# A change to a kernel

A Trainium2 kernel in Tile for eight cores. Each change is traced through the code before it is run; then its result is given, and at the end why.

## The inputs

From the reference program:

~~~python
kernel_name = 'mk_flamingo_gated_d1_seqx_r2_1c6727'
~~~

The reference program's inputs, by name, type and shape, before any split over the cores:

~~~text
x: bfloat16 [4, 1024, 512]
ctx_1024: bfloat16 [4, 64, 512]
g_xattn: bfloat16 [1]
g_ffn: bfloat16 [1]
L0_xattn_w_q: bfloat16 [512, 1024]
L0_xattn_w_k: bfloat16 [512, 1024]
L0_xattn_w_v: bfloat16 [512, 1024]
L0_xattn_w_o: bfloat16 [1024, 512]
L0_ffn_w_gate: bfloat16 [1536, 512]
L0_ffn_w_up: bfloat16 [1536, 512]
L0_ffn_w_down: bfloat16 [512, 1536]
~~~

## The kernel

This version passes the check below. Lines that stand in the diff are not repeated here, as marked.

~~~python
import numpy as np
import concourse.bass as bass
import concourse.tile as tile
from concourse import mybir
from concourse.libnrt import PhysicalAddress, get_dma_mask_from_physical, logical_to_physical_core_id
F32 = mybir.dt.float32
BF = mybir.dt.bfloat16
I16 = mybir.dt.int16
U16 = mybir.dt.uint16
ALU = mybir.AluOpType
AX = mybir.AxisListType
ACTF = mybir.ActivationFunctionType
RG = [list(range(8))]
ALL = ("core_a", "core_b", "hbm")
QMAX = 32767.0
def input_shard_spec():
    return {
        "x": (("core_a", "core_b"), "hbm", None),
        "ctx_1024": (("core_a", "core_b"), None, None),
        "L0_ffn_w_gate": (ALL, None),
        "L0_ffn_w_up": (ALL, None),
        "L0_ffn_w_down": (ALL, None),
    }
def kernel(tc, ins, outs):
    nc = tc.nc
    out = outs[0]
    x, ctx = ins["x"], ins["ctx_1024"]
    V, S, G, P = nc.vector, nc.scalar, nc.gpsimd, nc.tensor
    causal = np.zeros((2, 128, 64), np.float32)
    for q in range(128):
        for k in range(64):
            if k > q:
# ... lines 33 to 39 stand in the diff
            return sb.tile(shape, dt, name=name)
        def TA(shape, dt, name):
            return sa.tile(shape, dt, name=name)
        def PS(shape, dt=F32):
            return pp.tile(shape, dt, name="ps", tag="ps")
        x_sb = TA([128, 4, 512], BF, "x_sb")
        ctx_sb = TA([64, 512], BF, "ctx_sb")
        wq_sb = TA([128, 4, 1024], BF, "wq_sb")
        wk_sb = TA([128, 4, 1024], BF, "wk_sb")
        wv_sb = TA([128, 4, 1024], BF, "wv_sb")
        wo_sb = TA([128, 8, 512], BF, "wo_sb")
        wg_sb = TA([96, 2, 512], BF, "wg_sb")
        wu_sb = TA([96, 2, 512], BF, "wu_sb")
        wd_sb = TA([128, 768], BF, "wd_sb")
        gg = T([128, 2], BF, "gg")
        cm = TA([128, 64], F32, "cm")
        xr = x[0].rearrange("(t p) d -> p t d", p=128)
        nc.sync.dma_start(out=x_sb[:, 0:2], in_=xr[:, 0:2])
        nc.scalar.dma_start(out=x_sb[:, 2:4], in_=xr[:, 2:4])
        nc.sync.dma_start(out=ctx_sb[:], in_=ctx[0])
        def load_half(w_sb, nm, h):
            nc.sync.dma_start(out=w_sb[:, :, 512 * h:512 * h + 512],
                              in_=ins[nm][:, 512 * h:512 * h + 512].rearrange("(t p) c -> p t c", p=128))
        load_half(wk_sb, "L0_xattn_w_k", 0)
        load_half(wq_sb, "L0_xattn_w_q", 0)
        nc.sync.dma_start(out=wg_sb[:], in_=ins["L0_ffn_w_gate"][:, :].rearrange("(t p) c -> p t c", p=96))
        nc.sync.dma_start(out=wu_sb[:], in_=ins["L0_ffn_w_up"][:, :].rearrange("(t p) c -> p t c", p=96))
        nc.sync.dma_start(out=cm[:], in_=causal_d[bass.ds(pid % 2, 1), :, :].rearrange("o p k -> (o p) k"))
        load_half(wq_sb, "L0_xattn_w_q", 1)
        load_half(wk_sb, "L0_xattn_w_k", 1)
        nc.sync.dma_start(out=wd_sb[:], in_=ins["L0_ffn_w_down"][:, :].rearrange("r (h c) -> (r h) c", h=2))
        nc.sync.dma_start(out=wv_sb[:], in_=ins["L0_xattn_w_v"][:, :].rearrange("(t p) c -> p t c", p=128))
# ... lines 72 to 102 stand in the diff
            inc = cc.remote_dma_broadcast_einops(dst, src, remote_sem=sem, **kw)
# ... lines 104 to 109 stand in the diff
        def rstd(rs, var):
            n = var.shape[-1]
            V.tensor_scalar(out=rs, in0=var, scalar1=1e-5, scalar2=None, op0=ALU.add)
            G.tensor_tensor(out=rs, in0=rs, in1=mhalf[:].to_broadcast([128, n]), op=ALU.pow)
        shared = [gurecv[:], drecv[:]] + [a[:] for a in arrecv]
        with tc.collective(replica_groups=RG, shared_outs=shared, sems=7) as cc:
            sems.extend(cc.sems)
            xn = TA([128, 4, 512], BF, "xn")
            xT = TA([128, 4, 512], BF, "xT")
            ctxT = TA([128, 4, 64], BF, "ctxT")
            pt = PS([128, 4, 64], BF)
            for k in range(4):
                P.transpose(pt[:, k, :], ctx_sb[:, k * 128:(k + 1) * 128], idb[:64, :64])
# ... lines 123 to 137 stand in the diff
                    P.transpose(pt[:, k, :], xn[:, t, k * 128:(k + 1) * 128], idb[:])
                S.copy(out=xT[:, :, t * 128:(t + 1) * 128], in_=pt[:])
            qT = TA([128, 8, 512], BF, "qT")
            def kv_half(h, w_sb, dst, scale):
                pk = PS([128, 4, 64])
                for j in range(4):
                    r = 4 * h + j
                    for k in range(4):
                        P.matmul(pk[:, j, :], lhsT=w_sb[:, k, r * 128:(r + 1) * 128], rhs=ctxT[:, k, :],
                                 start=(k == 0), stop=(k == 3))
                for u in range(2):
                    s = slice(64 * u, 64 * u + 64)
                    V.tensor_scalar(out=dst[s, 4 * h:4 * h + 4, s], in0=pk[s], scalar1=scale, scalar2=None,
                                    op0=ALU.mult)
            def q_tile(r):
                pq = PS([128, 512])
                for k in range(4):
                    P.matmul(pq[:], lhsT=wq_sb[:, k, r * 128:(r + 1) * 128], rhs=xT[:, k, :],
                             start=(k == 0), stop=(k == 3))
                S.copy(out=qT[:, r, :], in_=pq[:])
            cmb = TA([128, 64], BF, "cmb")
            x2 = T([128, 4, 512], F32, "x2")
            xl = T([128, 4, 512], F32, "xl")
            m1 = T([128, 4], F32, "m1")
            vp = TA([128, 8, 512], BF, "vp")
            PTs, mxs, pns, pvs = {}, {}, {}, {}
            units = [(0, 0), (1, 0), (0, 1), (1, 1), (2, 0), (2, 1), (3, 0), (3, 1)]
            def scores(u, mx):
                t, n = units[u]
                sc = PS([128, 8, 64])
                if t == 0:
                    P.matmul(sc[:], lhsT=id100[:], rhs=cmb[:].unsqueeze(1).to_broadcast([128, 8, 64]),
                             start=True, stop=False)
                if mx is not None:
                    P.matmul(sc[:], lhsT=idn[:], rhs=mx[:].unsqueeze(2).to_broadcast([128, 8, 64]),
                             start=(t > 0), stop=False)
                for j in range(4):
                    r = 4 * n + j
                    P.matmul(sc[:, 2 * j:2 * j + 2, :], lhsT=qT[:, r, t * 128:(t + 1) * 128], rhs=kbd[:, r, :],
                             start=(j == 0 and t > 0 and mx is None), stop=(j == 3))
                return sc
            def st_a(u):
                sc = scores(u, None)
                if u < 4:
                    mxs[u] = TA([128, 8], BF, f"mx{u}")
                    V.tensor_reduce(out=mxs[u][:], in_=sc[:], op=ALU.max, axis=AX.X)
                else:
                    mx = TA([128, 8], F32, f"mx{u}")
                    V.tensor_reduce(out=mx[:], in_=sc[:], op=ALU.max, axis=AX.X)
                    mxs[u] = sa.tile([128, 8, 64], F32, name="df", tag="df", bufs=2)
                    V.tensor_tensor(out=mxs[u][:], in0=sc[:], in1=mx[:].unsqueeze(2).to_broadcast([128, 8, 64]),
                                    op=ALU.subtract)
            def st_b(u):
                sc = scores(u, mxs[u]) if u < 4 else mxs[u]
                pe = sa.tile([128, 8, 64], BF, name="pe", tag="pe", bufs=4)
                S.activation(out=pe[:], in_=sc[:], func=ACTF.Exp)
                sm = TA([128, 8], F32, f"sm{u}")
                V.tensor_reduce(out=sm[:], in_=pe[:], op=ALU.add, axis=AX.X)
                V.reciprocal(out=sm[:], in_=sm[:])
                pn = sa.tile([128, 8, 64], BF, name="pn", tag="pn", bufs=4)
                (G if u < 7 else V).tensor_tensor(out=pn[:], in0=pe[:], in1=sm[:].unsqueeze(2).to_broadcast([128, 8, 64]), op=ALU.mult)
                pns[u] = pn
            def st_t(u):
                ptr = PS([128, 4, 128], BF)
                for j in range(4):
                    P.transpose(ptr[:, j, :], pns[u][:, 2 * j:2 * j + 2, :].rearrange("p h k -> p (h k)"), idb[:])
                PT = TA([128, 4, 128], BF, f"PT{u}")
                S.copy(out=PT[:], in_=ptr[:])
                PTs[units[u]] = PT
            def pv(t):
                po = PS([128, 512])
                P.matmul(po[:], lhsT=idb[:], rhs=x_sb[:, t, :], start=True, stop=False)
                for r in range(8):
                    P.matmul(po[:], lhsT=PTs[t, r // 4][:, r % 4, :], rhs=vp[:, r, :], start=False, stop=(r == 7))
                st = T([128, 6], F32, f"st2{t}")
                mv = T([128, 2], F32, f"mv2{t}")
                rs = T([128, 1], F32, f"rs2{t}")
                V.bn_stats(out=st[:], in_=po[:])
                V.bn_aggr(out=mv[:], in_=st[:])
                rstd(rs[:], mv[:, 1:2])
                nb = T([128, 1], F32, f"nb{t}")
                if t < 3:
                    V.tensor_scalar(out=nb[:], in0=mv[:, 0:1], scalar1=-1.0, scalar2=None, op0=ALU.mult)
                    G.tensor_tensor(out=nb[:], in0=nb[:], in1=rs[:], op=ALU.mult)
                pvs[t] = po, mv, rs, nb
            def pv_out(t):
                po, mv, rs, nb = pvs[t]
                if t < 3:
                    S.activation(out=xl[:, t, :], in_=po[:], func=ACTF.Identity, scale=rs[:], bias=nb[:])
                else:
                    V.tensor_scalar(out=xl[:, t, :], in0=po[:], scalar1=mv[:, 0:1], scalar2=rs[:],
                                    op0=ALU.subtract, op1=ALU.mult)
                S.copy(out=x2[:, t, :], in_=po[:])
            def xl_max(t):
                V.tensor_reduce(out=m1[:, t:t + 1], in_=xl[:, t, :], op=ALU.max, axis=AX.X, apply_absolute_value=True)
            wgq = TA([96, 2, 512], BF, "wgq")
            wuq = TA([96, 2, 512], BF, "wuq")
            wdq = TA([128, 768], BF, "wdq")
            def dequant(dst, src, np_, n, nm):
                nb = n // 32
                s3 = src.rearrange("p (b e) -> p b e", e=32)
                mx = TA([np_, nb], F32, nm + "mx")
                V.tensor_reduce(out=mx[:], in_=s3, op=ALU.max, axis=AX.X, apply_absolute_value=True)
                sc = TA([np_, nb], F32, nm + "sc")
                V.tensor_scalar(out=sc[:], in0=mx[:], scalar1=1.0 / 7.0, scalar2=1e-12, op0=ALU.mult, op1=ALU.max)
                rc = TA([np_, nb], F32, nm + "rc")
                V.reciprocal(out=rc[:], in_=sc[:])
                wi = TA([np_, nb, 32], I16, nm + "wi")
                V.tensor_tensor(out=wi[:], in0=s3, in1=rc[:].unsqueeze(2).to_broadcast([np_, nb, 32]), op=ALU.mult)
                return lambda: G.tensor_tensor(out=dst.rearrange("p (b e) -> p b e", e=32), in0=wi[:],
                                               in1=sc[:].unsqueeze(2).to_broadcast([np_, nb, 32]), op=ALU.mult)
            def gu_transpose(w, wqq):
                pt = PS([128, 4, 192], BF)
                for k in range(4):
                    for t in range(2):
                        P.transpose(pt[:, k, t * 96:(t + 1) * 96], wqq[:, t, k * 128:(k + 1) * 128], idb[:96, :96])
                S.copy(out=gusrc[:, :, w].rearrange("p c k -> p k c"), in_=pt[:])
            def v_proj(r):
                pa = PS([128, 512])
                P.matmul(pa[:], lhsT=vbd[:, r, :], rhs=wo_sb[:, r, :], start=True, stop=True)
                S.activation(out=vp[:, r, :], in_=pa[:], func=ACTF.Copy, scale=tg[:, 0:1])
            x_transpose(0)
            x_transpose(1)
            kv_half(0, wk_sb, kbd, 0.125)
            x_transpose(2)
            x_transpose(3)
            for r in range(4):
                q_tile(r)
            V.tensor_copy(out=cmb[:], in_=cm[:])
            gd = dequant(wgq[:].rearrange("p t c -> p (t c)"), wg_sb[:].rearrange("p t c -> p (t c)"), 96, 1024, "dg")
            gd()
# ... lines 269 to 274 stand in the diff
            st_b(0)
            q_tile(6)
            q_tile(7)
            kv_half(1, wk_sb, kbd, 0.125)
# ... lines 279 to 308 stand in the diff
            S.copy(out=dsrc[:].rearrange("q (h c) r -> q h c r", h=2),
# ... lines 310 to 329 stand in the diff
            xl_max(2)
# ... lines 331 to 336 stand in the diff
                return sf.tile(shape, dt, name=name)
# ... lines 338 to 344 stand in the diff
            def allmax_post(i, mq, mult):
                g = T([128, 1], F32, f"arg{i}")
                V.tensor_reduce(out=g[:], in_=arrecv[i][:].rearrange("p r q -> p q r"), op=ALU.max, axis=AX.X)
                s = T([128, 1], F32, f"scl{i}")
                r = T([128, 1], F32, f"rcl{i}")
                V.tensor_scalar(out=s[:], in0=g[:], scalar1=mq, scalar2=1e-12, op0=ALU.mult, op1=ALU.max)
                V.reciprocal(out=r[:], in_=s[:])
                if mult is not None:
                    V.tensor_scalar(out=r[:], in0=r[:], scalar1=mult, scalar2=None, op0=ALU.mult)
                return s, r
            def scaled(nm, src, k):
                o = T([128, 1], F32, nm)
# ... lines 357 to 382 stand in the diff
            mg = T([128, 12], F32, "mg")
# ... lines 384 to 498 stand in the diff
                S.activation(out=oi[:, 0:6], in_=of[:, 0:6, ts], func=ACTF.Copy, scale=r4[:, 0:1])
# ... lines 500 to 526 stand in the diff
                base = arm.logical - me
# ... lines 528 to 542 stand in the diff
~~~

## The check

Each version is built for the chip and then run in the instruction-level simulator with its race detector on. The run must end, and the outputs must be finite and agree with the reference within bounds. A version can fail by a data race, a semaphore race, a deadlock, NaN or inf, wrong values, a read of memory that it has not written, or a refusal by the build. The simulator fills memory that was never written with NaN and refuses most reads of bytes that still belong to an earlier tile. Tile gives a tile its slot at its first write; tiles of one tag take their slots in the order in which the code first writes them, while other ready work may be reordered; a deadlock over slots is found when the kernel is built.

## Change 1, to the kernel above

~~~diff
--- before.py
+++ after.py
@@ -33,7 +33,9 @@
                 causal[0, q, k] = -100.0
     causal_d = nc.inline_tensor(causal, name="causal_tab")
     pid = nc.sync.partition_id()
-    with tc.sbuf_pool(name="sb", bufs=1) as sb, tc.psum_pool(name="ps", bufs=8) as pp:
+    with tc.sbuf_pool(name="sb", bufs=1) as sb:
+        poolPA = tc.psum_pool(name="ps", bufs=8)
+        pp = poolPA.__enter__()
         poolA = tc.sbuf_pool(name="sba", bufs=1)
         sa = poolA.__enter__()
         def T(shape, dt, name):
@@ -72,31 +74,12 @@
         nc.sync.dma_start(out=wo_sb[:], in_=ins["L0_xattn_w_o"][:, :].rearrange("(t p) c -> p t c", p=128))
         nc.sync.dma_start(out=gg[:, 0:1], in_=ins["g_xattn"][:].partition_broadcast(128))
         nc.sync.dma_start(out=gg[:, 1:2], in_=ins["g_ffn"][:].partition_broadcast(128))
-        warm = TA([128, 512], BF, "warm")
-        V.memset(warm[:], 0.0)
-        idf = T([128, 128], F32, "idf")
-        idb = T([128, 128], BF, "idb")
-        idn = T([128, 128], BF, "idn")
-        id100 = T([128, 128], BF, "id100")
-        G.memset(idf[:], 0.0)
-        G.affine_select(out=idf[:], in_=idf[:], compare_op=ALU.not_equal, fill=1.0, base=0,
-                        pattern=[[-1, 128]], channel_multiplier=1)
-        V.tensor_copy(out=idb[:], in_=idf[:])
-        V.tensor_scalar(out=idn[:], in0=idf[:], scalar1=-1.0, scalar2=None, op0=ALU.mult)
-        V.tensor_scalar(out=id100[:], in0=idf[:], scalar1=100.0, scalar2=None, op0=ALU.mult)
-        mhalf = T([128, 1], F32, "mhalf")
-        V.memset(mhalf[:], -0.5)
-        kbd = TA([128, 8, 128], BF, "kbd")
-        vbd = TA([128, 8, 128], BF, "vbd")
-        V.memset(kbd[:], 0.0)
-        G.memset(vbd[:], 0.0)
         gusrc = TA([128, 192, 2, 4], BF, "gusrc")
         dsrc = TA([128, 12, 64], BF, "dsrc")
         gurecv = T([128, 8, 192, 2, 4], BF, "gurecv")
         drecv = T([128, 8, 12, 64], BF, "drecv")
         armax = [T([128, 1], F32, f"armax{i}") for i in range(5)]
         arrecv = [T([128, 8, 1], F32, f"arrecv{i}") for i in range(5)]
-        yb = [T([128, 512], BF, f"yb{t}") for t in range(4)]
         sems = []
         def send(cc, dst, src, **kw):
             sem = sems.pop(0)
@@ -104,6 +87,24 @@
             cc.wait_inc(sem, inc, acquire=[dst])
         man = tc.manual_schedule()
         man.__enter__()
+        warm = TA([128, 512], BF, "warm")
+        V.memset(warm[:], 0.0)
+        idf = T([128, 128], F32, "idf")
+        idb = T([128, 128], BF, "idb")
+        idn = T([128, 128], BF, "idn")
+        id100 = T([128, 128], BF, "id100")
+        mhalf = T([128, 1], F32, "mhalf")
+        kbd = TA([128, 8, 128], BF, "kbd")
+        vbd = TA([128, 8, 128], BF, "vbd")
+        G.memset(idf[:], 0.0)
+        G.affine_select(out=idf[:], in_=idf[:], compare_op=ALU.not_equal, fill=1.0, base=0,
+                        pattern=[[-1, 128]], channel_multiplier=1)
+        V.memset(mhalf[:], -0.5)
+        V.memset(kbd[:], 0.0)
+        V.tensor_copy(out=idb[:], in_=idf[:])
+        V.tensor_scalar(out=idn[:], in0=idf[:], scalar1=-1.0, scalar2=None, op0=ALU.mult)
+        V.tensor_scalar(out=id100[:], in0=idf[:], scalar1=100.0, scalar2=None, op0=ALU.mult)
+        G.memset(vbd[:], 0.0)
         pw = PS([128, 512])
         for i in range(14):
             P.matmul(pw[:], lhsT=warm[:, 0:128], rhs=warm[:], start=True, stop=True)
@@ -123,15 +124,20 @@
             S.copy(out=ctxT[:], in_=pt[:])
             mv1 = T([128, 4, 2], F32, "mv1")
             rs1 = T([128, 4], F32, "rs1")
-            for q in range(2):
+            def stats1(q):
                 for t in (2 * q, 2 * q + 1):
                     st = T([128, 6], F32, f"st1{t}")
                     V.bn_stats(out=st[:], in_=x_sb[:, t, :])
                     V.bn_aggr(out=mv1[:, t, :], in_=st[:])
                 rstd(rs1[:, 2 * q:2 * q + 2], mv1[:, 2 * q:2 * q + 2, 1])
-            for t in range(4):
-                V.tensor_scalar(out=xn[:, t, :], in0=x_sb[:, t, :], scalar1=mv1[:, t, 0:1], scalar2=rs1[:, t:t + 1],
-                                op0=ALU.subtract, op1=ALU.mult)
+            def normal1(q):
+                for t in (2 * q, 2 * q + 1):
+                    V.tensor_scalar(out=xn[:, t, :], in0=x_sb[:, t, :], scalar1=mv1[:, t, 0:1],
+                                    scalar2=rs1[:, t:t + 1], op0=ALU.subtract, op1=ALU.mult)
+            stats1(0)
+            stats1(1)
+            normal1(0)
+            normal1(1)
             def x_transpose(t):
                 pt = PS([128, 4, 128], BF)
                 for k in range(4):
@@ -269,6 +275,8 @@
             ud = dequant(wuq[:].rearrange("p t c -> p (t c)"), wu_sb[:].rearrange("p t c -> p (t c)"), 96, 1024, "du")
             ud()
             st_a(0)
+            dd = dequant(wdq[:], wd_sb[:], 128, 768, "dd")
+            dd()
             q_tile(4)
             q_tile(5)
             st_a(1)
@@ -279,30 +287,16 @@
             st_b(1)
             st_a(2)
             gu_transpose(0, wgq)
+            st_t(0)
+            st_a(3)
+            st_b(2)
             gu_transpose(1, wuq)
-            st_t(0)
             send(cc, gurecv[:].rearrange("p r c w t -> p r (c w t)"), gusrc[:].rearrange("p c w t -> p (c w t)"),
                  repeat="R p f -> S p R f")
+            st_t(1)
             kv_half(0, wv_sb, vbd, 1.0)
-            st_a(3)
-            st_b(2)
-            st_t(1)
-            dd = dequant(wdq[:], wd_sb[:], 128, 768, "dd")
-            kv_half(1, wv_sb, vbd, 1.0)
-            tg = T([128, 2], F32, "tg")
-            S.activation(out=tg[:], in_=gg[:], func=ACTF.Tanh)
-            dd()
             st_a(4)
             st_b(3)
-            for r in range(4):
-                v_proj(r)
-            st_t(2)
-            st_a(5)
-            st_b(4)
-            for r in range(4, 8):
-                v_proj(r)
-            st_t(3)
-            pv(0)
             pt = PS([128, 6, 128], BF)
             for c in range(6):
                 P.transpose(pt[:, c, :], wdq[:, c * 128:(c + 1) * 128], idb[:])
@@ -310,20 +304,36 @@
                    in_=pt[:].rearrange("q c (r h) -> q h c r", h=2))
             send(cc, drecv[:].rearrange("p r t c -> p r (t c)"), dsrc[:].rearrange("p t c -> p (t c)"),
                  repeat="R p f -> S p R f")
+            tg = T([128, 2], F32, "tg")
+            S.activation(out=tg[:], in_=gg[:], func=ACTF.Tanh)
+            kv_half(1, wv_sb, vbd, 1.0)
+            st_t(2)
+            v_proj(0)
+            st_a(5)
+            st_b(4)
+            v_proj(1)
+            v_proj(2)
+            st_t(3)
+            v_proj(3)
             st_a(6)
             st_b(5)
+            v_proj(4)
+            v_proj(5)
             st_t(4)
-            pv_out(0)
-            xl_max(0)
-            pv(1)
+            v_proj(6)
+            v_proj(7)
+            pv(0)
             st_a(7)
             st_b(6)
             st_t(5)
+            pv_out(0)
+            pv(1)
+            xl_max(0)
+            st_b(7)
+            st_t(6)
             pv_out(1)
+            pv(2)
             xl_max(1)
-            st_b(7)
-            pv(2)
-            st_t(6)
             st_t(7)
             pv_out(2)
             pv(3)
@@ -331,6 +341,13 @@
             pv_out(3)
             xl_max(3)
             poolA.__exit__(None, None, None)
+            poolPA.__exit__(None, None, None)
+            poolPF = tc.psum_pool(name="psf", bufs=1, reuse_waits="tile")
+            pf = poolPF.__enter__()
+            def PB(shape, dt=F32):
+                return pf.tile(shape, dt, name="pb", tag="pb", bufs=3)
+            def P1(shape, dt=F32):
+                return pf.tile(shape, dt, name="p1", tag="p1", bufs=2)
             poolF = tc.sbuf_pool(name="sbf", bufs=1, reuse_waits="tile")
             sf = poolF.__enter__()
             def TF(shape, dt, name):
@@ -338,7 +355,7 @@
             def allmax_pre(i, src):
                 a = T([128, 1], F32, f"arl{i}")
                 V.tensor_reduce(out=a[:], in_=src, op=ALU.max, axis=AX.X)
-                pm = PS([128, 128])
+                pm = P1([128, 128])
                 P.transpose(pm[:], a[:].to_broadcast([128, 128]), idf[:])
                 V.tensor_reduce(out=armax[i][:], in_=pm[:], op=ALU.max, axis=AX.X)
                 send(cc, arrecv[i][:], armax[i][:], repeat="R p f -> S p R f")
@@ -357,26 +374,28 @@
                 V.tensor_scalar(out=o[:], in0=src, scalar1=k, scalar2=None, op0=ALU.mult)
                 return o
             def keep_warm(n):
-                pw = PS([128, 512])
+                pw = P1([128, 512])
                 for _ in range(n):
                     P.matmul(pw[:], lhsT=idb[:], rhs=gurecv[:, 0, 0:64, :, :], start=True, stop=True)
             allmax_pre(0, m1[:])
             xqT = TF([128, 4, 512], BF, "xqT")
             pts = []
-            for k in range(4):
-                pt = PS([128, 512])
-                for t in range(4):
-                    P.transpose(pt[:, t * 128:(t + 1) * 128], xl[:, t, k * 128:(k + 1) * 128], idf[:])
+            for k in range(0, 4, 2):
+                pt = PB([128, 2, 512])
+                for c in range(2):
+                    for t in range(4):
+                        P.transpose(pt[:, c, t * 128:(t + 1) * 128], xl[:, t, (k + c) * 128:(k + c + 1) * 128], idf[:])
                 pts.append(pt)
             keep_warm(6)
             s1, r1 = allmax_post(0, 1.0 / QMAX, None)
-            for k in range(4):
-                xi = sf.tile([128, 512], I16, name="xi", tag="xi", bufs=2)
-                if k % 2:
-                    S.activation(out=xi[:], in_=pts[k][:], func=ACTF.Copy, scale=r1[:, 0:1])
-                else:
-                    V.tensor_scalar(out=xi[:], in0=pts[k][:], scalar1=r1[:, 0:1], scalar2=None, op0=ALU.mult)
-                V.tensor_copy(out=xqT[:, k, :], in_=xi[:])
+            xis = [sf.tile([128, 2, 512], I16, name="xi", tag="xi", bufs=2) for _ in range(2)]
+            for c in range(2):
+                S.activation(out=xis[1][:, c], in_=pts[1][:, c], func=ACTF.Copy, scale=r1[:, 0:1])
+            for c in range(2):
+                V.tensor_scalar(out=xis[0][:, c], in0=pts[0][:, c], scalar1=r1[:, 0:1], scalar2=None, op0=ALU.mult)
+                V.tensor_copy(out=xqT[:, c], in_=xis[0][:, c])
+            for c in range(2):
+                V.tensor_copy(out=xqT[:, 2 + c], in_=xis[1][:, c])
             s1q = scaled("s1q", s1[:], 1.0 / QMAX)
             Gf = TF([128, 12, 512], F32, "Gf")
             Uf = TF([128, 12, 512], F32, "Uf")
@@ -384,115 +403,141 @@
             mu = T([128, 12], F32, "mu")
             def wcols(w, k, i):
                 return gurecv[:].rearrange("p r c w k -> p (r c) w k")[:, 128 * i:128 * i + 128, w, k]
-            def proj(w, i, dst, mm):
-                pg = PS([128, 512])
-                for k in range(4):
-                    P.matmul(pg[:], lhsT=wcols(w, k, i), rhs=xqT[:, k, :], start=(k == 0), stop=(k == 3))
-                S.copy(out=dst[:, i, :], in_=pg[:])
-                V.tensor_reduce(out=mm[:, i:i + 1], in_=pg[:], op=ALU.max, axis=AX.X, apply_absolute_value=True)
+            def proj_mm(w, j, dst):
+                pg = PB([128, 2, 512])
+                for c in range(2):
+                    for k in range(4):
+                        P.matmul(pg[:, c, :], lhsT=wcols(w, k, 2 * j + c), rhs=xqT[:, k, :], start=(k == 0),
+                                 stop=(k == 3))
+                S.copy(out=dst[:, 2 * j:2 * j + 2, :], in_=pg[:])
+                return pg
+            def proj_max(j, pg, mm):
+                V.tensor_reduce(out=mm[:, j:j + 1], in_=pg[:], op=ALU.max, axis=AX.XY, apply_absolute_value=True)
+            def pair(tile_, j):
+                return tile_[:, 2 * j:2 * j + 2, :].rearrange("p a b -> p (a b)")
             uq = TF([128, 12, 512], I16, "uq")
             sgn = TF([128, 12, 512], BF, "sgn")
-            m3 = T([128, 12], F32, "m3")
-            def sign_prod(i):
-                G.tensor_tensor(out=sgn[:, i, :], in0=Gf[:, i, :], in1=Uf[:, i, :], op=ALU.mult)
-            def half_sign(i):
-                G.tensor_scalar(out=sgn[:, i, :], in0=sgn[:, i, :], scalar1=0.0, scalar2=-0.5, op0=ALU.is_ge,
-                                op1=ALU.add)
-            gqs, sgs, aqs, sqs = {}, {}, {}, {}
-            def chain_gq(i):
-                gqs[i] = sf.tile([128, 512], I16, name="gq", tag="gq", bufs=3)
-                V.tensor_scalar(out=gqs[i][:], in0=Gf[:, i, :], scalar1=r2[:, 0:1], scalar2=None, op0=ALU.mult)
-            def chain_sig(i):
-                sgs[i] = sf.tile([128, 512], F32, name="sg", tag="sg", bufs=3)
-                S.activation(out=sgs[i][:], in_=gqs[i][:], func=ACTF.Sigmoid, scale=s2[:, 0:1])
-                aqs[i] = sf.tile([128, 512], I16, name="aq", tag="aq", bufs=3)
-                S.activation(out=aqs[i][:], in_=Gf[:, i, :], func=ACTF.Abs, scale=r2[:, 0:1])
-            def chain_sq(i):
-                sqs[i] = sf.tile([128, 512], U16, name="sq", tag="sq", bufs=3)
-                V.tensor_scalar(out=sqs[i][:], in0=sgs[i][:], scalar1=65536.0, scalar2=65535.0,
+            m3 = T([128, 6], F32, "m3")
+            gqs, sgs, aqs, sqs, ups, gis = {}, {}, {}, {}, {}, {}
+            def sign_prod(j):
+                for i in (2 * j, 2 * j + 1):
+                    G.tensor_tensor(out=sgn[:, i, :], in0=Gf[:, i, :], in1=Uf[:, i, :], op=ALU.mult)
+            def up_mm(j):
+                ups[j] = proj_mm(1, j, Uf)
+                sign_prod(j)
+            def chain_gq(j):
+                gqs[j] = sf.tile([128, 1024], I16, name="gq", tag="gq", bufs=3)
+                V.tensor_scalar(out=gqs[j][:], in0=pair(Gf, j), scalar1=r2[:, 0:1], scalar2=None, op0=ALU.mult)
+            def chain_sig(j):
+                sgs[j] = sf.tile([128, 1024], F32, name="sg", tag="sg", bufs=2)
+                S.activation(out=sgs[j][:], in_=gqs[j][:], func=ACTF.Sigmoid, scale=s2[:, 0:1])
+                aqs[j] = sf.tile([128, 1024], I16, name="aq", tag="aq", bufs=2)
+                S.activation(out=aqs[j][:], in_=pair(Gf, j), func=ACTF.Abs, scale=r2[:, 0:1])
+            def chain_sq(j):
+                sqs[j] = sf.tile([128, 1024], U16, name="sq", tag="sq", bufs=2)
+                V.tensor_scalar(out=sqs[j][:], in0=sgs[j][:], scalar1=65536.0, scalar2=65535.0,
                                 op0=ALU.mult, op1=ALU.min)
-            def chain_b(i):
-                V.tensor_tensor_reduce(out=Gf[:, i, :], in0=aqs[i][:], in1=sqs[i][:], scale=1.0, scalar=0.0,
-                                       op0=ALU.mult, op1=ALU.max, accum_out=m3[:, i:i + 1])
-            def u_quant(i):
-                S.activation(out=uq[:, i, :], in_=Uf[:, i, :], func=ACTF.Abs, scale=ru[:, 0:1])
+            def chain_b(j):
+                V.tensor_tensor_reduce(out=pair(Gf, j), in0=aqs[j][:], in1=sqs[j][:], scale=1.0, scalar=0.0,
+                                       op0=ALU.mult, op1=ALU.max, accum_out=m3[:, j:j + 1])
+            def u_quant(j):
+                S.activation(out=pair(uq, j), in_=pair(Uf, j), func=ACTF.Abs, scale=ru[:, 0:1])
             sdum = T([128, 1], F32, "sdum")
             S.activation(out=sdum[:], in_=tg[:, 0:1], func=ACTF.Sigmoid)
-            for i in range(12):
-                proj(0, i, Gf, mg)
-            allmax_pre(1, mg[:])
-            nu = 0
-            def up():
-                nonlocal nu
-                if nu < 12:
-                    proj(1, nu, Uf, mu)
-                    sign_prod(nu)
-                    nu += 1
-            up()
-            up()
+            for j in range(6):
+                proj_max(j, proj_mm(0, j, Gf), mg)
+            allmax_pre(1, mg[:, 0:6])
+            up_mm(0)
             s2, r2 = allmax_post(1, s1q[:], s1[:])
-            uqn = 0
             chain_gq(0)
-            for j in range(14):
-                if j + 1 < 12:
-                    chain_gq(j + 1)
-                if j < 12:
-                    chain_sig(j)
-                if 0 <= j - 2 < 12:
-                    chain_b(j - 2)
-                up()
-                if 0 <= j - 1 < 12:
-                    chain_sq(j - 1)
-                up()
-                if j == 6:
-                    allmax_pre(2, mu[:])
-                    sg16 = scaled("sg16", s2[:], 1.0 / 65536.0)
-                    sg16q = scaled("sg16q", s2[:], 1.0 / 65536.0 / QMAX)
-                if j > 6:
-                    half_sign(j - 7)
-                if j == 9:
-                    su, ru = allmax_post(2, s1q[:], s1[:])
-                if j >= 10:
-                    u_quant(uqn)
-                    uqn += 1
+            chain_gq(1)
+            proj_max(0, ups[0], mu)
+            chain_sig(0)
+            up_mm(1)
+            up_mm(2)
+            chain_sq(0)
+            proj_max(1, ups[1], mu)
+            chain_b(0)
+            chain_gq(2)
+            proj_max(2, ups[2], mu)
+            chain_sig(1)
+            up_mm(3)
+            up_mm(4)
+            chain_sq(1)
+            proj_max(3, ups[3], mu)
+            chain_b(1)
+            chain_gq(3)
+            proj_max(4, ups[4], mu)
+            chain_sig(2)
+            up_mm(5)
+            chain_sq(2)
+            proj_max(5, ups[5], mu)
+            allmax_pre(2, mu[:, 0:6])
+            sg16 = scaled("sg16", s2[:], 1.0 / 65536.0)
+            sg16q = scaled("sg16q", s2[:], 1.0 / 65536.0 / QMAX)
+            chain_b(2)
+            chain_gq(4)
+            chain_sig(3)
+            chain_sq(3)
+            chain_b(3)
+            chain_gq(5)
+            su, ru = allmax_post(2, s1q[:], s1[:])
+            suq = scaled("suq", su[:], 1.0 / QMAX)
+            chain_sig(4)
+            u_quant(0)
+            chain_sq(4)
+            chain_b(4)
+            chain_sig(5)
+            u_quant(1)
+            chain_sq(5)
+            chain_b(5)
             allmax_pre(3, m3[:])
-            half_sign(7)
-            half_sign(8)
-            for _ in range(4):
-                u_quant(uqn)
-                uqn += 1
-            suq = scaled("suq", su[:], 1.0 / QMAX)
+            u_quant(2)
+            u_quant(3)
             s3, r3 = allmax_post(3, sg16q[:], sg16[:])
+            m4 = T([128, 6], F32, "m4")
+            of = Uf
+            def g_quant(j):
+                gis[j] = sf.tile([128, 1024], I16, name="gi", tag="gi", bufs=3)
+                if j == 4:
+                    V.tensor_scalar(out=gis[j][:], in0=pair(Gf, j), scalar1=r3[:, 0:1], scalar2=None, op0=ALU.mult)
+                else:
+                    S.activation(out=gis[j][:], in_=pair(Gf, j), func=ACTF.Copy, scale=r3[:, 0:1])
+            def o_prod(j):
+                V.tensor_tensor_reduce(out=pair(of, j), in0=gis[j][:], in1=pair(uq, j), scale=1.0, scalar=0.0,
+                                       op0=ALU.mult, op1=ALU.max, accum_out=m4[:, j:j + 1])
+            g_quant(0)
+            g_quant(1)
+            o_prod(0)
+            u_quant(4)
+            g_quant(2)
+            o_prod(1)
             s23 = T([128, 1], F32, "s23")
             s23q = T([128, 1], F32, "s23q")
-            m4 = T([128, 12], F32, "m4")
-            of = Uf
-            gis = {}
-            for i in range(13):
-                if i < 12:
-                    gis[i] = sf.tile([128, 512], I16, name="gi", tag="gi", bufs=3)
-                    S.activation(out=gis[i][:], in_=Gf[:, i, :], func=ACTF.Copy, scale=r3[:, 0:1])
-                    if uqn < 12 and i % 2 == 0:
-                        u_quant(uqn)
-                        uqn += 1
-                if i in (1, 4, 7):
-                    half_sign(9 + i // 3)
-                if i == 1:
-                    V.tensor_tensor(out=s23[:], in0=s3[:], in1=su[:], op=ALU.mult)
-                    V.tensor_tensor(out=s23q[:], in0=s3[:], in1=suq[:], op=ALU.mult)
-                if i > 0:
-                    k = i - 1
-                    V.tensor_tensor_reduce(out=of[:, k, :], in0=gis[k][:], in1=uq[:, k, :], scale=1.0, scalar=0.0,
-                                           op0=ALU.mult, op1=ALU.max, accum_out=m4[:, k:k + 1])
+            V.tensor_tensor(out=s23[:], in0=s3[:], in1=su[:], op=ALU.mult)
+            V.tensor_tensor(out=s23q[:], in0=s3[:], in1=suq[:], op=ALU.mult)
+            g_quant(4)
+            g_quant(3)
+            o_prod(2)
+            u_quant(5)
+            o_prod(3)
+            g_quant(5)
+            o_prod(4)
+            o_prod(5)
             allmax_pre(4, m4[:])
+            def sign_of(t):
+                ts = slice(t * 128, (t + 1) * 128)
+                S.activation(out=sgn[:, :, ts], in_=sgn[:, :, ts], func=ACTF.Sign)
+            sign_of(0)
             keep_warm(9)
             s4, r4 = allmax_post(4, s23q[:], s23[:])
             cf = T([128, 1], F32, "cf")
-            V.tensor_scalar(out=cf[:], in0=s4[:], scalar1=tg[:, 1:2], scalar2=2.0, op0=ALU.mult, op1=ALU.mult)
+            V.tensor_tensor(out=cf[:], in0=s4[:], in1=tg[:, 1:2], op=ALU.mult)
         oq = TF([128, 12, 512], BF, "oq")
-        yr = [TF([128, 8, 512], BF, f"yr{t}") for t in range(4)]
-        with tc.collective(replica_groups=RG, shared_outs=[a[:] for a in yr], sems=4) as cc:
-            pys = {}
+        pieces = [(0, 0, 256), (0, 256, 512), (1, 0, 512), (2, 0, 512), (3, 0, 512)]
+        yb = [TF([128, b - a], BF, f"yb{q}") for q, (_, a, b) in enumerate(pieces)]
+        yr = [TF([128, 8, b - a], BF, f"yr{q}") for q, (_, a, b) in enumerate(pieces)]
+        with tc.collective(replica_groups=RG, shared_outs=[a[:] for a in yr], sems=10) as cc:
             def o_quant(t):
                 ts = slice(t * 128, (t + 1) * 128)
                 oi = sf.tile([128, 12, 128], I16, name="oi", tag="oi", bufs=2)
@@ -500,27 +545,35 @@
                 V.tensor_scalar(out=oi[:, 6:12], in0=of[:, 6:12, ts], scalar1=r4[:, 0:1], scalar2=None, op0=ALU.mult)
                 V.tensor_tensor(out=oq[:, 6:12, ts], in0=oi[:, 6:12], in1=sgn[:, 6:12, ts], op=ALU.mult)
                 V.tensor_tensor(out=oq[:, 0:6, ts], in0=oi[:, 0:6], in1=sgn[:, 0:6, ts], op=ALU.mult)
-            def down(t):
-                py = PS([128, 8, 64])
+            pys = {}
+            def down(q):
+                t, a, b = pieces[q]
+                py = P1([128, (b - a) // 64, 64])
                 for i in (*range(6, 12), *range(6)):
-                    P.matmul(py[:], lhsT=oq[:, i, t * 128:(t + 1) * 128], rhs=drecv[:, :, i, :],
+                    P.matmul(py[:], lhsT=oq[:, i, t * 128:(t + 1) * 128], rhs=drecv[:, a // 64:b // 64, i, :],
                              start=(i == 6), stop=(i == 5))
-                pys[t] = py
-            def final(t):
-                V.scalar_tensor_tensor(out=yb[t][:], in0=pys[t][:].rearrange("p r c -> p (r c)"), scalar=cf[:, 0:1],
-                                       in1=x2[:, t, :], op0=ALU.mult, op1=ALU.add)
+                pys[q] = py
+            def final(q):
+                t, a, b = pieces[q]
+                V.scalar_tensor_tensor(out=yb[q][:], in0=pys[q][:].rearrange("p r c -> p (r c)"), scalar=cf[:, 0:1],
+                                       in1=x2[:, t, a:b], op0=ALU.mult, op1=ALU.add)
             o_quant(0)
             down(0)
+            down(1)
+            sign_of(1)
             o_quant(1)
-            down(1)
             final(0)
+            final(1)
+            down(2)
+            sign_of(2)
             o_quant(2)
-            down(2)
-            final(1)
+            final(2)
+            down(3)
+            sign_of(3)
             o_quant(3)
-            down(3)
-            final(2)
             final(3)
+            down(4)
+            final(4)
             rows = out[:, :, :].rearrange("b (h t p) d -> t p (b h) d", h=2, t=4, p=128)
             for arm in tc.SwitchCoreId([mybir.EngineType.Pool, mybir.EngineType.SP], n=512):
                 me = arm.logical % 8
@@ -528,15 +581,24 @@
                 phys = [logical_to_physical_core_id(base + r, arm.node_id_4, trn_type="TRN2") for r in range(8)]
                 to0 = [get_dma_mask_from_physical(phys[r], phys[0]) for r in range(8)]
                 root = PhysicalAddress.from_phys(phys[0])
-                for t in range(4):
-                    if me:
-                        cc.remote_dma(yr[t][:, me, :], yb[t][:], remote_sem=cc.sems[t], pid=root.pnc,
+                count = [bin(m).count("1") for m in to0]
+                if me:
+                    for q in range(5):
+                        cc.remote_dma(yr[q][:, me, :], yb[q][:], remote_sem=cc.sems[2 * q + me // 4], pid=root.pnc,
                                       routing_id=root.rid, dma_engine_mask=to0[me])
-                    else:
-                        if t == 0:
-                            cc.wait_entry_barrier(synchronizes=[yr[0][:]])
-                        cc.wait_inc(cc.sems[t], sum(bin(m).count("1") for m in to0[1:]), acquire=[yr[t][:]])
-                        nc.sync.dma_start(out=rows[t][:, 0], in_=yb[t][:])
-                        nc.sync.dma_start(out=rows[t][:, 1:8], in_=yr[t][:, 1:8, :])
+                    continue
+                cc.wait_entry_barrier(synchronizes=[yr[0][:]])
+                for q in range(5):
+                    cc.wait_inc(cc.sems[2 * q], sum(count[1:4]), acquire=[yr[q][:, 1:4, :]])
+                    cc.wait_inc(cc.sems[2 * q + 1], sum(count[4:8]), acquire=[yr[q][:, 4:8, :]])
+                def put(q, part):
+                    t, a, b = pieces[q]
+                    lo, hi = ((0, 1), (1, 4), (4, 8))[part]
+                    src = yr[q][:, lo:hi, :] if part else yb[q][:].unsqueeze(1)
+                    nc.sync.dma_start(out=rows[t][:, lo:hi, a:b], in_=src)
+                for q, part in ((0, 0), (0, 1), (1, 0), (1, 1), (0, 2), (1, 2), (2, 0), (2, 1), (2, 2), (3, 0), (3, 1),
+                                (3, 2), (4, 0), (4, 1), (4, 2)):
+                    put(q, part)
         man.__exit__(None, None, None)
         poolF.__exit__(None, None, None)
+        poolPF.__exit__(None, None, None)
~~~

### Trace

1. Hunks in order.
 - The PSUM pool `ps` becomes `poolPA`, entered by hand.
 - Constants move inside `manual_schedule`, and `yb` leaves `sb`.
 - Layer-norm splits into `stats1`/`normal1`.
 - `dd`, `tg`, `v_proj`, `pv` and the sends are reordered.
 - `poolPA` closes and `psf` opens, with tags `pb` (3 × [128,2,512] F32) and `p1` (2).
 - `xi`, `gq`, `sg`, `aq`, `sq` and `gi` double in width; `sg`, `aq` and `sq` drop to two buffers.
 - Gate and up run in pairs, with `m3` and `m4` now 6 wide.
 - Sign comes from `ACTF.Sign`, and `cf` loses its factor 2.
 - The output is cut into five `pieces`, with ten semaphores.

2. Constants. `G.memset(idf[:], 0.0)` and `affine_select` precede `V.tensor_copy(out=idb[:], in_=idf[:])`, so each later name has a writer. `kbd` and `vbd` are zeroed before `kv_half` writes the diagonal blocks. The first `idb` use is the `ctxT` transpose, after all of these.

3. Does the attention reorder read anything early?
 - `pv(0)` needs units 0 and 2: `st_t(0)` and `st_t(2)` are earlier. It also needs all of `vp`, and `v_proj(7)` stands directly above it.
 - `pv(1)` needs units 1 and 3; `st_t(3)` is earlier. `pv(2)` follows `st_t(5)`, and `pv(3)` follows `st_t(7)`.
 - `v_proj(0)` needs `tg` and `vbd`. `S.activation(out=tg[:]...)` and both `kv_half(..., wv_sb, ...)` calls precede it.
 - `wdq` is complete at `dd()`, before its transposes.

4. Slots in that phase. `df` has two: units 4 and 5 fill them, and `st_a(6)` needs `df4`, whose reader `st_b(4)` is earlier. `st_a(7)` follows `st_b(5)`. `pn` has four, and each `st_t(u)` releases one; at most two are outstanding. No cycle appears.

5. PSUM after `poolPA` closes. One `pb` tile is 2·512·4 = 4096 B, two banks; three take six. `p1` takes two, giving eight exactly. Each matmul writes `pg[:, c, :]`, 2048 B in one bank, as the Trainium skill's PSUM page requires. The copy reads two banks, and its errata page allows several PSUM banks in one read.

6. `pb` rotation. `pts[0]` and `pts[1]` hold two slots and gate 0 takes the third. Gate 1 needs a free slot, and `pts[0]` is freed by the `tensor_scalar` pair that precedes it. In the up phase `ups[0]` is freed by `proj_max(0)` before `up_mm(1)`. `up_mm(3)` and `up_mm(4)` follow `proj_max(1)` and `proj_max(2)`. The last, `up_mm(5)`, follows `proj_max(4)`. `p1`: `down(0)` and `down(1)` take both slots; `final(0)` and `final(1)` free them before `down(2)`.

7. Two-buffer tags. `chain_sig(2)` reuses `sg0` and `aq0`, freed by `chain_sq(0)` and `chain_b(0)`, both earlier. `chain_sig(5)` needs `chain_b(3)`, also earlier. `gi` is first written in the order 0, 1, 2, 4, 3, 5: tile 4 takes slot 0 after `o_prod(0)`, tile 3 takes slot 1 after `o_prod(1)`, tile 5 takes slot 2 after `o_prod(2)`. All are issued earlier.

8. Values. Is an in-place buffer overwritten too soon? `chain_b(1)` overwrites `Gf` pair 1 after `up_mm(1)` has issued its `sign_prod`; `chain_b(5)` likewise follows `up_mm(5)`. `o_prod(4)` overwrites `Uf` pair 4 after `u_quant(4)`; `o_prod(5)` follows `u_quant(5)`. `m3`, `m4`, `mg[:, 0:6]` and `mu[:, 0:6]` have every column written. The old sign was ±0.5 with a factor 2 in `cf`; now it is ±1 with factor 1. A zero product differs only where a factor is zero. The scale arithmetic agrees.

9. Output. Sender `me` increments `cc.sems[2 * q + me // 4]`: cores 1–3 use the even semaphore, cores 4–7 the odd. The waits are `sum(count[1:4])` and `sum(count[4:8])`, so every increment is counted. Indices reach 9 of ten. Row 0 of `yr` is never read, because part 0 uses `yb`. Piece 1 covers 256:512, `drecv[:, 4:8]`, and `py` is [128,4,64]; shapes agree. `wait_entry_barrier` still names only `yr[0]`; its builder meaning is not printed.

10. SBUF in the final phase: do the doubled tiles fit? Both `sb` and `sf` are open, with `sa` closed. Bytes per partition in `sb`, large tiles only:
 - `idf` 512, `idb`, `idn` and `id100` 768: 1280.
 - `gurecv` 8·192·2·4·2 = 24576.
 - `drecv` 8·12·64·2 = 12288.
 - `x2` and `xl`, 8192 each: 16384.
 - Sum 54528.

11. Named tiles in `sf`:
 - `xqT` 4096.
 - `Gf` and `Uf`, 24576 each: 49152.
 - `uq`, `sgn` and `oq`, 12288 each: 36864.
 - `yb` 512 + 512 + 3·1024 = 4096.
 - `yr` eight times that: 32768.
 - Sum 126976.

12. Tags in `sf`: `xi` 2·2048 = 4096; `gq` 3·2048 = 6144; `sg` 2·4096 = 8192; `aq` 4096; `sq` 4096; `gi` 6144; `oi` 2·12·128·2 = 6144. Sum 38912. The total is 54528 + 126976 + 38912 = 220416 B, 215.25 KiB, before any small tile.

13. The Trainium skill's SBUF page gives 224 KiB active and about 208 KiB usable after the DMA descriptor scratch. The total is about 7,500 B over.

14. Does the version before the change fit the same count? `sb` held 54528 + 4096 for `yb` = 58624. `sf` held 122880 in named tiles and 2048 + 3072 + 6144 + 3072 + 3072 + 3072 + 6144 = 26624 in tags. That is 208128 B, 203.25 KiB, leaving about 4,700 B for small tiles, so it is consistent with the limit. The change adds 12288 B: `xi` 2048, `gq` 3072, `sg` 2048, `aq` 1024, `sq` 1024, `gi` 3072. Moving `yb` between the two open pools saves nothing here.

15. Could tags share bytes? Slots are shared within a tag, and these tags differ. `poolF` closes only at the end, so `xi` and `xqT` keep their space beside `yr` unless the allocator reclaims finished tiles across tags. No printed line does that. The one open doubt is whether the harness reserves the full 16 KiB scratch; with no reserve, 215.25 KiB would fit under 224.

16. Weighing. Ordering, slots, semaphores, shapes and values all close on printed lines. The one count that does not close is SBUF space in the final phase, about 7 KiB over the usable figure before small tiles. Such a fault would be met at the build, ahead of any run. The forecast is a refusal for lack of space, with real doubt about the exact limit.

Verdict before the run: the build refuses it (chance of passing: 40 in 100).

### Result

The version was refused by the build.

~~~text
ValueError: Not enough space for pool "sbf" with 162 kb per partition, max_allocated=0 in MemoryType.SB. There was 152.40625 kb per partition left
Pool allocated at kernel.py:402
~~~

## Trying a fix

Steps 11 to 13 found this: their 126976 + 38912 B are the message's 162 kb for "sbf", against 152.40625 kb left. The repair must free 9824 B. `xi`, `gq` and `gi` slots are equal and used in turn, so one tag frees 10240 B.

~~~diff
--- before.py
+++ after.py
@@ -389,5 +389,5 @@
             keep_warm(6)
             s1, r1 = allmax_post(0, 1.0 / QMAX, None)
-            xis = [sf.tile([128, 2, 512], I16, name="xi", tag="xi", bufs=2) for _ in range(2)]
+            xis = [sf.tile([128, 2, 512], I16, name="xi", tag="gq", bufs=3) for _ in range(2)]
             for c in range(2):
                 S.activation(out=xis[1][:, c], in_=pts[1][:, c], func=ACTF.Copy, scale=r1[:, 0:1])
@@ -499,5 +499,5 @@
             of = Uf
             def g_quant(j):
-                gis[j] = sf.tile([128, 1024], I16, name="gi", tag="gi", bufs=3)
+                gis[j] = sf.tile([128, 1024], I16, name="gi", tag="gq", bufs=3)
                 if j == 4:
                     V.tensor_scalar(out=gis[j][:], in0=pair(Gf, j), scalar1=r3[:, 0:1], scalar2=None, op0=ALU.mult)
~~~

The pool falls to 152 kb, 416 B under what was left. The new risk is rotation through three slots: `gq1` and `gq2` follow the copies that read `xi`, `gi0` to `gi2` follow `chain_sig(3)` to `chain_sig(5)`, and the later `gi` tiles follow `o_prod(0)` to `o_prod(2)`. No cycle appears. A second fault, hidden because the build stopped at this pool, remains the larger risk. Chance of passing: 80 in 100.

The patched version was refused by the build.

~~~text
(TensorTensor: I-300)Source Kernel "test_kernel:timed_kernel"File "kernel.py",line 253 [INTERNAL_ERROR] [NCC_IBIR766] Instruction I-300 (TensorTensor) cannot run on engine Pool: the Pool engine does not support a mixed int/float TensorTensor (in0=int16, in1=float32). This is an instruction-specific engine requirement. Please check if the opcode is allowed to run on this engine with this exact instruction configuration. - Please open a support ticket at https:/issues/new. You may also be able to obtain more information using the 'XLA_IR_DEBUG' and 'XLA_HLO_DEBUG' environment variables.
~~~

### A second try, on top of the first

The first try's fault is gone: "sbf" is no longer named, and another refusal shows. At line 253 a Pool `TensorTensor` has in0=int16 and in1=float32. Counting through the hunks, line 253 is the `return lambda: G.tensor_tensor(` in `dequant`: `wi` is `I16`, `sc` is `F32`. Change 1 leaves that line as it was; the printed lines do not explain why the earlier version was accepted with it. `gd()`, `ud()` and the moved `dd()` all issue it. The product needs an engine that takes mixed inputs. The Vector engine already does so at the `oq` products, where `oi` is `I16` and `sgn` is `BF`, so the same operation moves there. The other printed `G.tensor_tensor` lines have float inputs only.

~~~diff
--- before.py
+++ after.py
@@ -251,5 +251,5 @@
                 wi = TA([np_, nb, 32], I16, nm + "wi")
                 V.tensor_tensor(out=wi[:], in0=s3, in1=rc[:].unsqueeze(2).to_broadcast([np_, nb, 32]), op=ALU.mult)
-                return lambda: G.tensor_tensor(out=dst.rearrange("p (b e) -> p b e", e=32), in0=wi[:],
+                return lambda: V.tensor_tensor(out=dst.rearrange("p (b e) -> p b e", e=32), in0=wi[:],
                                                in1=sc[:].unsqueeze(2).to_broadcast([np_, nb, 32]), op=ALU.mult)
             def gu_transpose(w, wqq):
~~~

One line serves all three calls, and no mixed integer and float product is left on Pool in the printed code. Operands, shapes, rounding through `wi` and space stay as they were. Each product follows its `wi` on the same engine and precedes its transposes, so no cycle is added. The remaining risk is another back-end refusal or a run-time fault that this message hid, in a large change that has not yet run. Chance of passing: 77 in 100.

The patched version passed the check.

The run confirms that the build and the simulator accept both patches together; the patched version was not run on a chip. The last patch cures the mixed-type refusal for the check, keeping the `I16` rounding. It gives up Pool's share of the `dequant` work beside Vector. Converting `wi` to float on Vector and keeping the Pool product would also remove the mixed pair; that was not tried. Neither hunk alone was shown to pass.

## Why change 1 failed

A pool must fit in the bytes that the pools still open leave; the message applies that rule to "sbf", and the skill's SBUF page gives about 208 KiB usable. Before the change `sf` needed 149504 B, because its tags were narrower and `yb` lay in `sb`.

The second refusal has its own rule, stated in its message: Pool does not take a `TensorTensor` with one integer and one float input. The product in `dequant` is the same in the kernel that passed at the start, so change 1 did not write it, and the printed lines do not show what let it through there. Vector takes such a pair, as the `oq` products show. The final run passes with both patches, and so bears out the two cures together.

On a chip. The build refuses this version, so no program exists and nothing reaches a chip.

The trace in hindsight. Steps 10 to 13 decided the first refusal: their count of `sf` agrees with the message to the byte. The excess of about 7,500 B was stated before small tiles; the message's excess of 9824 B leaves about 2,300 B for those if about 208 KiB is usable.

The result settles the two doubts of step 15: tags did not share bytes, and the space left was too little. Step 9 left `wait_entry_barrier` open; the patched version passes with it unchanged. Step 14's sum for the earlier kernel leaves about 4,700 B, room for those small tiles, which agrees with that kernel passing.

No step compared input types with the engine of an instruction, so the second refusal lay outside the trace. Step 16 put the likely fault at the build, and both refusals came there.

To carry over. When a change widens tiles in a pool that stays open beside other large pools, sum every tag as buffers times bytes plus all named tiles, add the other open pool, and compare with about 208 KiB per partition. Count a tile moved between two open pools as no saving. Then check each Pool `TensorTensor` for one integer and one float input, in unchanged lines too: one build refusal can hide another.
